# A change to a kernel

A Trainium2 kernel in Tile for eight cores. Each change is traced through the code before it is run; then its result is given, and at the end why.

## The inputs

From the reference program:

~~~python
kernel_name = 'mk_conv_seq_d2_conv_nchw192_r2_2932e1'
~~~

The reference program's inputs, by name, type and shape, before any split over the cores:

~~~text
x: bfloat16 [8, 96, 64, 64]
L0_conv_router_w: bfloat16 [4, 96]
L0_conv_router_b: bfloat16 [4]
L0_conv_fc1_w: bfloat16 [4, 192, 96]
L0_conv_fc1_b: bfloat16 [4, 192]
L0_conv_fc2_w: bfloat16 [4, 96, 192]
L0_conv_fc2_b: bfloat16 [4, 96]
L0_conv_scale: bfloat16 [1]
L1_conv_gamma: bfloat16 [96]
L1_conv_beta: bfloat16 [96]
L1_conv_W_in: bfloat16 [96, 384]
L1_conv_conv_w: bfloat16 [192, 4]
L1_conv_conv_b: bfloat16 [192]
L1_conv_W_xproj: bfloat16 [192, 38]
L1_conv_W_dt: bfloat16 [6, 192]
L1_conv_b_dt: bfloat16 [192]
L1_conv_A_log: bfloat16 [192, 16]
L1_conv_D: bfloat16 [192]
L1_conv_W_out: bfloat16 [192, 96]
~~~

## The kernel

This version passes the check below. Lines that stand in the diff are not repeated here, as marked.

~~~python
import concourse.bass as bass
import concourse.tile as tile
from concourse import mybir
from concourse.kernels.custom_comms.mesh import tile_mesh_allgather_device
BF = mybir.dt.bfloat16
F32 = mybir.dt.float32
ALU = mybir.AluOpType
AF = mybir.ActivationFunctionType
AX = mybir.AxisListType
L = 4096
C = 96
E = 4
HID = 192
DI = 192
NS = 16
T = 1024
NCH = L // T
def input_shard_spec():
    return {"x": (("core_a", "core_b", "hbm"), None, None, None)}
def kernel(tc, ins, outs):
    nc = tc.nc
    PS = bass.MemoryType.PSUM
    DR = bass.MemoryType.DRAM
    out = outs[0]
# ... lines 25 to 39 stand in the diff
        idb = cst.tile([128, 128], BF, name="idb")
        nc.vector.tensor_copy(idb[:], idf[:])
        xv = ins["x"][0].rearrange("c h w -> c (h w)")
# ... lines 43 to 50 stand in the diff
            for (k, r0, r1, e, h0) in ((3 * p, 0, 128, 2 * p, 0), (3 * p + 1, 0, 64, 2 * p, 128), (3 * p + 1, 64, 128, 2 * p + 1, 128), (3 * p + 2, 0, 128, 2 * p + 1, 0)):
                n = r1 - r0
                nc.scalar.dma_start(w1n[r0:r1, k, :], w1[e, h0:h0 + n, :])
                nc.scalar.dma_start(w2n[:, k, r0:r1], w2[e, :, h0:h0 + n])
                nc.gpsimd.dma_start(b1n[r0:r1, k:k + 1], b1v[e, h0:h0 + n, :])
        w1T = cst.tile([96, 6, 128], BF, name="w1T")
        w2T = cst.tile([128, 8, C], BF, name="w2T")
        nc.vector.memset(w2T[:], 0.0)
        for k in range(6):
            q = pst()
            mm(q[0:96, 0:128], w1n[:, k, :], idb[:])
            nc.scalar.copy(w1T[:, k, :], q[0:96, 0:128])
        for e in range(4):
            kf = 3 * (e // 2) + (0 if e % 2 == 0 else 2)
            kh = 3 * (e // 2) + 1
            q = pst()
            mm(q[:, 0:96], w2n[:, kf, :], idb[0:96, 0:96])
            nc.vector.tensor_copy(w2T[:, 2 * e, :], q[:, 0:96])
            q = pst()
            mm(q[:, 0:96], w2n[:, kh, :], idb[0:96, 0:96])
            s = slice(0, 64) if e % 2 == 0 else slice(64, 128)
            nc.vector.tensor_copy(w2T[s, 2 * e + 1, :], q[s, 0:96])
        b1f = cst.tile([128, 6], F32, name="b1f")
        nc.vector.tensor_copy(b1f[:], b1n[:])
        rwn = cst.tile([4, C], BF, name="rwn")
        nc.gpsimd.dma_start(rwn[:], ins["L0_conv_router_w"][:, :])
        rwT = cst.tile([96, 4], BF, name="rwT")
        q = pst()
        mm(q[0:96, 0:4], rwn[:], idb[0:4, 0:4])
        nc.vector.tensor_copy(rwT[:], q[0:96, 0:4])
        rbb = cst.tile([128, 4], BF, name="rbb")
        nc.gpsimd.dma_start(rbb[:], ins["L0_conv_router_b"][:].partition_broadcast(128))
        scb = cst.tile([128, 1], BF, name="scb")
        nc.gpsimd.dma_start(scb[:], ins["L0_conv_scale"][:].partition_broadcast(128))
        scf = cst.tile([128, 1], F32, name="scf")
        nc.vector.tensor_copy(scf[:], scb[:])
        b2r = cst.tile([1, 4 * C], BF, name="b2r")
        nc.gpsimd.dma_start(b2r[:], ins["L0_conv_fc2_b"][:, :].rearrange("e c -> (e c)").unsqueeze(0))
        ones = cst.tile([1, 128], BF, name="ones")
# ... lines 90 to 106 stand in the diff
                nc.gpsimd.dma_start(t[p0:p1, :], src[s0:s0 + p1 - p0].unsqueeze(1))
            f = cst.tile([128, 1], F32, name=name)
            nc.vector.tensor_copy(f[:], t[:])
            return f
        FR = ((0, 128, 0),)
        MR = ((0, 64, 128), (64, 128, 128))
        cbF = col("cbF", ins["L1_conv_conv_b"], FR)
        cbM = col("cbM", ins["L1_conv_conv_b"], MR)
        bdF = col("bdF", ins["L1_conv_b_dt"], FR)
        bdM = col("bdM", ins["L1_conv_b_dt"], MR)
        dF = col("dF", ins["L1_conv_D"], FR)
        dM = col("dM", ins["L1_conv_D"], MR)
        gmb = cst.tile([96, 2], BF, name="gmb")
        nc.gpsimd.dma_start(gmb[:, 0:1], ins["L1_conv_gamma"][:].unsqueeze(1))
        nc.gpsimd.dma_start(gmb[:, 1:2], ins["L1_conv_beta"][:].unsqueeze(1))
        gmf = cst.tile([96, 2], F32, name="gmf")
        nc.vector.tensor_copy(gmf[:], gmb[:])
        dgF = cst.tile([128, 128], BF, name="dgF")
        dgM = cst.tile([128, 128], BF, name="dgM")
        nc.vector.tensor_scalar(dgF[:], idf[:], dF[:], None, ALU.mult)
        nc.vector.tensor_scalar(dgM[:], idf[:], dM[:], None, ALU.mult)
        wx = ins["L1_conv_W_xproj"]
        wxF = cst.tile([128, 38], BF, name="wxF")
        nc.gpsimd.dma_start(wxF[:], wx[0:128, :])
        wxMf = cst.tile([128, 38], BF, name="wxMf")
        wxMr = cst.tile([128, 38], BF, name="wxMr")
        nc.vector.memset(wxMf[:], 0.0)
        nc.vector.memset(wxMr[:], 0.0)
        nc.gpsimd.dma_start(wxMf[0:64, :], wx[128:192, :])
        nc.gpsimd.dma_start(wxMr[64:128, :], wx[128:192, :])
        wdt = ins["L1_conv_W_dt"]
        wdF = cst.tile([6, 128], BF, name="wdF")
        nc.gpsimd.dma_start(wdF[:], wdt[:, 0:128])
        wdMf = cst.tile([6, 128], BF, name="wdMf")
        wdMr = cst.tile([6, 128], BF, name="wdMr")
        nc.vector.memset(wdMf[:], 0.0)
        nc.vector.memset(wdMr[:], 0.0)
        nc.gpsimd.dma_start(wdMf[:, 0:64], wdt[:, 128:192])
        nc.gpsimd.dma_start(wdMr[:, 64:128], wdt[:, 128:192])
        def negA(name, rows):
            t = cst.tile([128, NS], BF, name=name + "_b")
            for (p0, p1, s0) in rows:
                nc.gpsimd.dma_start(t[p0:p1, :], ins["L1_conv_A_log"][s0:s0 + p1 - p0, :])
            f = cst.tile([128, NS], F32, name=name)
            nc.scalar.activation(f[:], t[:], AF.Exp)
            nc.vector.tensor_scalar(f[:], f[:], -1.0, None, ALU.mult)
            return f
        AF_ = negA("AF", FR)
        AM_ = negA("AM", MR)
        dgA = {}
        for X, A_ in (("F", AF_), ("M", AM_)):
            t = cst.tile([128, NS, 128], BF, name="dgA" + X)
            for n in range(NS):
                nc.vector.tensor_scalar(t[:, n, :], idf[:], A_[:, n:n + 1], None, ALU.mult)
            dgA[X] = t
        dgA["R"] = dgA["F"]
        wo = ins["L1_conv_W_out"]
        woF = cst.tile([128, C], BF, name="woF")
        woM = cst.tile([64, C], BF, name="woM")
        nc.gpsimd.dma_start(woF[:], wo[0:128, :])
        nc.gpsimd.dma_start(woM[:], wo[128:192, :])
        nc.vector.tensor_scalar(woF[:], woF[:], 0.5, None, ALU.mult)
        nc.vector.tensor_scalar(woM[:], woM[:], 0.5, None, ALU.mult)
# ... lines 170 to 176 stand in the diff
        zd1 = dr.tile([64, L], BF, name="zd1")
        scr = {d: dr.tile([NCH, NS, T], BF, name="scr" + d) for d in "fr"}
# ... lines 179 to 269 stand in the diff
        def rv(i0, p, k):
# ... lines 271 to 457 stand in the diff
~~~

## The check

Each version is built for the chip and then run in the instruction-level simulator with its race detector on. The run must end, and the outputs must be finite and agree with the reference within bounds. A version can fail by a data race, a semaphore race, a deadlock, NaN or inf, wrong values, a read of memory that it has not written, or a refusal by the build. The simulator fills memory that was never written with NaN and refuses most reads of bytes that still belong to an earlier tile. Tile gives a tile its slot at its first write; tiles of one tag take their slots in the order in which the code first writes them, while other ready work may be reordered; a deadlock over slots is found when the kernel is built.

## Change 1, to the kernel above

~~~diff
--- before.py
+++ after.py
@@ -25,15 +25,17 @@
     from contextlib import ExitStack
     with ExitStack() as es:
         cst = es.enter_context(tc.tile_pool(name="cst", bufs=1))
-        wk = es.enter_context(tc.tile_pool(name="wk", bufs=2))
+        wk = es.enter_context(tc.tile_pool(name="wk", bufs=1))
         sc = es.enter_context(tc.tile_pool(name="sc", bufs=2))
         psm = es.enter_context(tc.tile_pool(name="psm", bufs=2, space=PS))
         psy = es.enter_context(tc.tile_pool(name="psy", bufs=1, space=PS))
         dr = es.enter_context(tc.tile_pool(name="dr", bufs=1, space=DR))
         def mm(o, l, r, start=True, stop=True):
             nc.tensor.matmul(o, lhsT=l, rhs=r, start=start, stop=stop)
-        def pst(shape=(128, 512)):
-            return psm.tile(list(shape), F32, name="mm", tag="mm")
+        def pst():
+            return psm.tile([128, 1024], F32, name="pt", tag="pt")
+        def lnexp():
+            nc.scalar.preload_act_table_set("natural_log_exp_and_others")
         idf = cst.tile([128, 128], F32, name="idf")
         nc.vector.memset(idf[:], 1.0)
         nc.gpsimd.affine_select(idf[:], idf[:], pattern=[[-1, 128]], compare_op=ALU.is_equal, fill=0.0, base=0, channel_multiplier=1)
@@ -43,8 +45,9 @@
         w1 = ins["L0_conv_fc1_w"]
         w2 = ins["L0_conv_fc2_w"]
         b1 = ins["L0_conv_fc1_b"]
-        w1n = cst.tile([128, 6, C], BF, name="w1n")
-        w2n = cst.tile([96, 6, 128], BF, name="w2n")
+        tmp = sc.tile([128, 4096], BF, name="ct", tag="ct", bufs=2)
+        w1n = tmp[:, 0:576].rearrange("p (k c) -> p k c", c=C)
+        w2n = tmp[0:96, 576:1344].rearrange("p (k c) -> p k c", c=128)
         b1n = cst.tile([128, 6], BF, name="b1n")
         b1v = b1[:, :].unsqueeze(2)
         for p in range(2):
@@ -90,17 +93,13 @@
         nc.vector.memset(ones[:], 1.0)
         win = cst.tile([96, 384], BF, name="win")
         nc.sync.dma_start(win[:], ins["L1_conv_W_in"][:, :])
-        cwb = cst.tile([96, 192, 4], BF, name="cwb")
-        nc.gpsimd.dma_start(cwb[:], ins["L1_conv_conv_w"][:, :].rearrange("e k -> (e k)").partition_broadcast(96))
+        cwb = tmp[0:96, 1344:2112].rearrange("p (e k) -> p e k", k=4)
+        nc.gpsimd.dma_start(tmp[0:96, 1344:2112], ins["L1_conv_conv_w"][:, :].rearrange("e k -> (e k)").partition_broadcast(96))
         wtF = cst.tile([96, 4, 128], BF, name="wtF")
-        wtMf = cst.tile([96, 4, 128], BF, name="wtMf")
-        wtMr = cst.tile([96, 4, 128], BF, name="wtMr")
-        nc.vector.memset(wtMf[:], 0.0)
-        nc.vector.memset(wtMr[:], 0.0)
+        wtM = cst.tile([96, 4, 64], BF, name="wtM")
         for k in range(4):
             nc.vector.tensor_tensor(wtF[:, k, :], win[:, 0:128], cwb[:, 0:128, k], ALU.mult)
-            nc.vector.tensor_tensor(wtMf[:, k, 0:64], win[:, 128:192], cwb[:, 128:192, k], ALU.mult)
-            nc.vector.tensor_tensor(wtMr[:, k, 64:128], win[:, 128:192], cwb[:, 128:192, k], ALU.mult)
+            nc.vector.tensor_tensor(wtM[:, k, :], win[:, 128:192], cwb[:, 128:192, k], ALU.mult)
         def col(name, src, bc_rows):
             t = cst.tile([128, 1], BF, name=name + "_b")
             for (p0, p1, s0) in bc_rows:
@@ -170,7 +169,8 @@
         xn = cst.tile([96, L + 6], BF, name="xn")
         nc.vector.memset(xn[:, 0:3], 0.0)
         nc.vector.memset(xn[:, L + 3:L + 6], 0.0)
-        yst = {X: cst.tile([128, L], BF, name="y" + X) for X in "FMR"}
+        yA = cst.tile([128, L], BF, name="yA")
+        yM = cst.tile([128, L], BF, name="yM")
         st = {X: cst.tile([128, NS], BF, name="st" + X) for X in "FMR"}
         x1d = dr.tile([128, L // 128, C], F32, name="x1d")
         zd0 = dr.tile([128, L], BF, name="zd0")
@@ -179,91 +179,117 @@
         dgd = {d: dr.tile([128, NS, 2, 4, 128], BF, name="dgd" + d) for d in "fr"}
         alls = dr.tile([8, 96, L], BF, name="alls")
         mined = dr.tile([96, L], BF, name="mined")
-        zt = sc.tile([128, 4, 2, 4, 128], BF, name="dg", tag="dg", bufs=3)
+        zt = sc.tile([128, 2, 2, 4, 128], BF, name="dg", tag="dg", bufs=6)
         nc.vector.memset(zt[:], 0.0)
         for d in "fr":
-            for g in range(4):
-                nc.sync.dma_start(dgd[d][:, 4 * g:4 * g + 4], zt[:])
-        def moe(c):
-            xs = wk.tile([96, T], BF, name="xs")
-            nc.sync.dma_start(xs[:], xv[:, c * T:(c + 1) * T])
-            x1T = wk.tile([128, 8, C], F32, name="x1T", bufs=1)
-            lg = pst()
-            lgv = lg[:, 0:32].rearrange("p (j e) -> p j e", e=4)
-            for j in range(8):
-                mm(lgv[:, j, :], xs[:, j * 128:j * 128 + 128], rwT[:])
-            l = wk.tile([128, 8, 4], F32, name="l")
-            nc.vector.tensor_tensor(l[:], lgv, rbb[:].unsqueeze(1).broadcast_to([128, 8, 4]), ALU.add)
-            m = wk.tile([128, 6, 8], F32, name="m")
-            tt = nc.vector.tensor_tensor
-            tt(m[:, 0], l[:, :, 0], l[:, :, 1], ALU.max)
-            tt(m[:, 1], l[:, :, 0], l[:, :, 1], ALU.min)
-            tt(m[:, 2], l[:, :, 2], l[:, :, 3], ALU.max)
-            tt(m[:, 3], l[:, :, 2], l[:, :, 3], ALU.min)
-            tt(m[:, 4], m[:, 0], m[:, 2], ALU.max)
-            tt(m[:, 5], m[:, 0], m[:, 2], ALU.min)
-            tt(m[:, 1], m[:, 1], m[:, 3], ALU.max)
-            tt(m[:, 5], m[:, 5], m[:, 1], ALU.max)
-            g = wk.tile([128, 8, 4], F32, name="g")
-            d = wk.tile([128, 8, 4], F32, name="d")
-            tt(m[:, 4], m[:, 4], m[:, 5], ALU.add)
-            nc.vector.scalar_tensor_tensor(d[:], m[:, 4].unsqueeze(2).broadcast_to([128, 8, 4]), -0.5, l[:], ALU.mult, ALU.add)
-            nc.scalar.activation(d[:], d[:], AF.Tanh)
-            nc.vector.tensor_scalar(d[:], d[:], 0.5, 0.5, ALU.mult, ALU.add)
-            tt(g[:], l[:], m[:, 5].unsqueeze(2).broadcast_to([128, 8, 4]), ALU.is_ge)
-            tt(g[:], g[:], d[:], ALU.mult)
-            nc.vector.tensor_scalar(g[:], g[:], scf[:], None, ALU.mult)
-            st6 = wk.tile([128, 8, 6], F32, name="st6")
-            mv = wk.tile([128, 8, 2], F32, name="mv")
-            for hf in range(2):
-                hid = wk.tile([128, 6, 512], BF, name="hid", bufs=1)
+            for g in range(8):
+                nc.sync.dma_start(dgd[d][:, 2 * g:2 * g + 2], zt[:])
+        tt = nc.vector.tensor_tensor
+        def moe_pieces(c):
+            S = {}
+            def p0():
+                xs = wk.tile([96, T], BF, name="xs")
+                nc.sync.dma_start(xs[:], xv[:, c * T:(c + 1) * T])
+                S["xs"] = xs
+                lg = pst()
+                lgv = lg[:, 0:32].rearrange("p (j e) -> p j e", e=4)
+                for j in range(8):
+                    mm(lgv[:, j, :], xs[:, j * 128:j * 128 + 128], rwT[:])
+                l = wk.tile([128, 8, 4], F32, name="l")
+                tt(l[:], lgv, rbb[:].unsqueeze(1).broadcast_to([128, 8, 4]), ALU.add)
+                m = wk.tile([128, 6, 8], F32, name="m")
+                tt(m[:, 0], l[:, :, 0], l[:, :, 1], ALU.max)
+                tt(m[:, 1], l[:, :, 0], l[:, :, 1], ALU.min)
+                tt(m[:, 2], l[:, :, 2], l[:, :, 3], ALU.max)
+                tt(m[:, 3], l[:, :, 2], l[:, :, 3], ALU.min)
+                tt(m[:, 4], m[:, 0], m[:, 2], ALU.max)
+                tt(m[:, 5], m[:, 0], m[:, 2], ALU.min)
+                tt(m[:, 1], m[:, 1], m[:, 3], ALU.max)
+                tt(m[:, 5], m[:, 5], m[:, 1], ALU.max)
+                g = wk.tile([128, 8, 4], F32, name="g")
+                d = wk.tile([128, 8, 4], F32, name="d")
+                tt(m[:, 4], m[:, 4], m[:, 5], ALU.add)
+                nc.vector.scalar_tensor_tensor(d[:], m[:, 4].unsqueeze(2).broadcast_to([128, 8, 4]), -0.5, l[:], ALU.mult, ALU.add)
+                tt(g[:], l[:], m[:, 5].unsqueeze(2).broadcast_to([128, 8, 4]), ALU.is_ge)
+                nc.vector.tensor_scalar(g[:], g[:], scf[:], 0.5, ALU.mult, ALU.mult)
+                hid = wk.tile([128, 6, T], BF, name="hid", tag="hid")
+                S["hid"], S["g"] = hid, g
                 for k in range(6):
                     q = pst()
-                    mm(q[:], w1T[:, k, :], xs[:, hf * 512:hf * 512 + 512])
+                    for hf in range(2):
+                        mm(q[:, hf * 512:hf * 512 + 512], w1T[:, k, :], xs[:, hf * 512:hf * 512 + 512])
                     nc.scalar.activation(hid[:, k, :], q[:], AF.Gelu, bias=b1f[:, k:k + 1])
-                for jh in range(4):
-                    j = hf * 4 + jh
+                nc.scalar.activation(d[:], d[:], AF.Tanh)
+                lnexp()
+                nc.vector.scalar_tensor_tensor(g[:], d[:], 1.0, g[:], ALU.add, ALU.mult)
+            def p1():
+                xs, hid, g = S["xs"], S["hid"], S["g"]
+                x1T = wk.tile([128, 8, C], F32, name="x1T")
+                mv = wk.tile([128, 8, 2], F32, name="mv")
+                st6 = wk.tile([128, 8, 6], F32, name="st6")
+                S["x1T"], S["mv"] = x1T, mv
+                for hf in range(2):
+                    ygs = []
+                    for jp in range(2):
+                        q = pst()
+                        for jh in range(2):
+                            j = hf * 4 + jp * 2 + jh
+                            b = jh * 512
+                            js = slice(j * 128, j * 128 + 128)
+                            mm(q[:, b:b + 384], ones[:], b2r[:], True, False)
+                            for e in range(4):
+                                kf = 3 * (e // 2) + (0 if e % 2 == 0 else 2)
+                                kh = 3 * (e // 2) + 1
+                                o = q[:, b + e * 96:b + e * 96 + 96]
+                                mm(o, hid[:, kf, js], w2T[:, 2 * e, :], False, False)
+                                mm(o, hid[:, kh, js], w2T[:, 2 * e + 1, :], False, e == 3)
+                        for jh in range(2):
+                            j = hf * 4 + jp * 2 + jh
+                            b = jh * 512
+                            yg = wk.tile([128, 4, C], BF, name="yg", bufs=4)
+                            tt(yg[:], q[:, b:b + 384].rearrange("p (e c) -> p e c", c=C), g[:, j, :].unsqueeze(2).broadcast_to([128, 4, C]), ALU.mult)
+                            ygs.append(yg)
                     q = pst()
-                    mm(q[:, 384:480], xs[:, j * 128:j * 128 + 128], idb[0:96, 0:96])
-                    mm(q[:, 0:384], ones[:], b2r[:], True, False)
-                    for e in range(4):
-                        kf = 3 * (e // 2) + (0 if e % 2 == 0 else 2)
-                        kh = 3 * (e // 2) + 1
-                        o = q[:, e * 96:e * 96 + 96]
-                        mm(o, hid[:, kf, jh * 128:jh * 128 + 128], w2T[:, 2 * e, :], False, False)
-                        mm(o, hid[:, kh, jh * 128:jh * 128 + 128], w2T[:, 2 * e + 1, :], False, e == 3)
-                    acc = x1T[:, j, :]
-                    nc.vector.tensor_copy(acc, q[:, 384:480])
-                    for e in range(4):
-                        nc.vector.scalar_tensor_tensor(acc, q[:, e * 96:e * 96 + 96], g[:, j, e:e + 1], acc, ALU.mult, ALU.add)
-                    nc.vector.bn_stats(st6[:, j, :], acc)
-                    nc.vector.bn_aggr(mv[:, j, :], st6[:, j, :])
-            nc.sync.dma_start(x1d[:, c * 8:c * 8 + 8, :], x1T[:])
-            rs = wk.tile([128, 8, 2], F32, name="rs")
-            nc.vector.tensor_scalar(rs[:, :, 0], mv[:, :, 1], 1e-5, None, ALU.add)
-            nc.scalar.activation(rs[:, :, 0], rs[:, :, 0], AF.Sqrt)
-            nc.vector.reciprocal(rs[:, :, 0], rs[:, :, 0])
-            nc.vector.scalar_tensor_tensor(rs[:, :, 1], mv[:, :, 0], -1.0, rs[:, :, 0], ALU.mult, ALU.mult)
-            for jj in range(2):
+                    for jj in range(4):
+                        j = hf * 4 + jj
+                        o = q[:, jj * 96:jj * 96 + 96]
+                        mm(o, xs[:, j * 128:j * 128 + 128], idb[0:96, 0:96], True, False)
+                        for e in range(4):
+                            mm(o, idb[:], ygs[jj][:, e, :], False, e == 3)
+                    nc.scalar.copy(x1T[:, hf * 4:hf * 4 + 4, :].rearrange("p j c -> p (j c)"), q[:, 0:384])
+                    for jj in range(4):
+                        j = hf * 4 + jj
+                        nc.vector.bn_stats(st6[:, j, :], q[:, jj * 96:jj * 96 + 96])
+                        nc.vector.bn_aggr(mv[:, j, :], st6[:, j, :])
+                nc.sync.dma_start(x1d[:, c * 8:c * 8 + 8, :], x1T[:])
+            def p2():
+                x1T, mv = S["x1T"], S["mv"]
+                rs = wk.tile([128, 8, 2], F32, name="rs")
+                nc.vector.tensor_scalar(rs[:, :, 0], mv[:, :, 1], 1e-5, None, ALU.add)
+                nc.scalar.activation(rs[:, :, 0], rs[:, :, 0], AF.Ln)
+                nc.scalar.activation(rs[:, :, 0], rs[:, :, 0], AF.Exp, scale=-0.5)
+                nc.vector.scalar_tensor_tensor(rs[:, :, 1], mv[:, :, 0], -1.0, rs[:, :, 0], ALU.mult, ALU.mult)
                 q = pst()
-                for j in range(4 * jj, 4 * jj + 4):
+                for j in range(8):
                     xh = wk.tile([128, C], BF, name="xh", bufs=4)
                     nc.vector.tensor_scalar(xh[:], x1T[:, j, :], rs[:, j, 0:1], rs[:, j, 1:2], ALU.mult, ALU.add)
-                    mm(q[0:96, (j % 4) * 128:(j % 4) * 128 + 128], xh[:], idb[:])
-                nc.vector.tensor_scalar(xn[:, 3 + c * T + jj * 512:3 + c * T + jj * 512 + 512], q[0:96, :], gmf[:, 0:1], gmf[:, 1:2], ALU.mult, ALU.add)
+                    mm(q[0:96, j * 128:j * 128 + 128], xh[:], idb[:])
+                nc.vector.tensor_scalar(xn[:, 3 + c * T:3 + c * T + T], q[0:96, :], gmf[:, 0:1], gmf[:, 1:2], ALU.mult, ALU.add)
+            return [p0, p1, p2]
         def zproj(c):
+            s0 = c * T
+            q = pst()
             for hf in range(2):
-                s0 = c * T + hf * 512
-                q = pst()
-                mm(q[:], win[:, 192:320], xn[:, 3 + s0:3 + s0 + 512])
-                z = wk.tile([128, 512], BF, name="z0")
-                nc.scalar.activation(z[:], q[:], AF.Silu)
-                nc.sync.dma_start(zd0[:, s0:s0 + 512], z[:])
-                q = pst()
-                mm(q[0:64, :], win[:, 320:384], xn[:, 3 + s0:3 + s0 + 512])
-                z = wk.tile([64, 512], BF, name="z1")
-                nc.scalar.activation(z[:], q[0:64, :], AF.Silu)
-                nc.sync.dma_start(zd1[:, s0:s0 + 512], z[:])
+                mm(q[:, hf * 512:hf * 512 + 512], win[:, 192:320], xn[:, 3 + s0 + hf * 512:3 + s0 + hf * 512 + 512])
+            z = wk.tile([128, T], BF, name="zo0")
+            nc.scalar.activation(z[:], q[:], AF.Silu)
+            nc.sync.dma_start(zd0[:, s0:s0 + T], z[:])
+            q = pst()
+            for hf in range(2):
+                mm(q[0:64, hf * 512:hf * 512 + 512], win[:, 320:384], xn[:, 3 + s0 + hf * 512:3 + s0 + hf * 512 + 512])
+            z = wk.tile([64, T], BF, name="zo1")
+            nc.scalar.activation(z[:], q[0:64, :], AF.Silu)
+            nc.sync.dma_start(zd1[:, s0:s0 + T], z[:])
         def fw(i0, p, k):
             s = i0 + p + k
             return xn[:, s:s + 1023:2]
@@ -271,187 +297,321 @@
             s = 3 + (L - 1 - i0 - p) + 3 - k
             e = s - 1023
             return xn[:, s:(e if e >= 0 else None):-2]
-        def prep(i):
-            R = {}
+        PB = {"F": 1, "M": 1, "R": 2}
+        def prep_pieces(i, R, zch=()):
             i0 = i * T
-            for X in "FRM":
-                R["xr" + X] = wk.tile([128, 2, 512], BF, name="xr" + X, bufs=1)
-                R["dts" + X] = wk.tile([128, 512], F32, name="dts" + X, bufs=1)
-                R["dte" + X] = wk.tile([128, 512], BF, name="dte" + X, bufs=1)
-                R["dto" + X] = wk.tile([128, 512], BF, name="dto" + X, bufs=1)
-                R["uT" + X] = wk.tile([128, 2, 4, 128], BF, name="uT" + X, bufs=1)
-            for X in "FRM":
-                for p in range(2):
+            db = {}
+            def p0():
+                for X in "FRM":
+                    R["xr" + X] = wk.tile([128, 2, 512], BF, name="xr" + X, bufs=PB[X])
                     q = pst()
-                    for k in range(4):
-                        if X == "M":
-                            mm(q[:], wtMf[:, k, :], fw(i0, p, k), k == 0, False)
-                            mm(q[:], wtMr[:, k, :], rv(i0, p, k), False, k == 3)
-                        else:
-                            mm(q[:], wtF[:, k, :], (fw if X == "F" else rv)(i0, p, k), k == 0, k == 3)
-                    nc.scalar.activation(R["xr" + X][:, p, :], q[:], AF.Silu, bias=(cbM if X == "M" else cbF)[:])
-            db = {}
-            for d, X, w in (("f", "F", wxMf), ("r", "R", wxMr)):
-                xr, xm = R["xr" + X], R["xrM"]
-                db[d] = wk.tile([38, 2, 512], BF, name="db" + d, bufs=1)
-                for p in range(2):
+                    for p in range(2):
+                        ps = slice(p * 512, p * 512 + 512)
+                        for k in range(4):
+                            if X == "M":
+                                mm(q[0:64, ps], wtM[:, k, :], fw(i0, p, k), k == 0, k == 3)
+                                mm(q[64:128, ps], wtM[:, k, :], rv(i0, p, k), k == 0, k == 3)
+                            else:
+                                mm(q[:, ps], wtF[:, k, :], (fw if X == "F" else rv)(i0, p, k), k == 0, k == 3)
+                    nc.scalar.activation(R["xr" + X][:].rearrange("p a b -> p (a b)"), q[:], AF.Silu, bias=(cbM if X == "M" else cbF)[:])
+                for c in zch:
+                    zproj(c)
+                lnexp()
+            def p1():
+                for d, X, w in (("f", "F", wxMf), ("r", "R", wxMr)):
+                    xr, xm = R["xr" + X], R["xrM"]
+                    db[d] = wk.tile([38, 2, 512], BF, name="db" + d)
                     q = pst()
-                    mm(q[0:38, :], wxF[:], xr[:, p, :], True, False)
-                    mm(q[0:38, :], w[:], xm[:, p, :], False, True)
-                    nc.vector.tensor_copy(db[d][:, p, :], q[0:38, :])
-                nc.sync.dma_start(scr[d][i], db[d][22:38, :, :].rearrange("n p j -> n (p j)"))
+                    for p in range(2):
+                        ps = slice(p * 512, p * 512 + 512)
+                        mm(q[0:38, ps], wxF[:], xr[:, p, :], True, False)
+                        mm(q[0:38, ps], w[:], xm[:, p, :], False, True)
+                    nc.vector.tensor_copy(db[d][:].rearrange("p a b -> p (a b)"), q[0:38, :])
+                    nc.sync.dma_start(scr[d][i], db[d][22:38, :, :].rearrange("n p j -> n (p j)"))
+                    q = pst()
+                    for blk in range(4):
+                        bs = slice(blk * 128, blk * 128 + 128)
+                        mm(q[:, blk * 32:blk * 32 + 32], xr[:, 0, bs], wxF[:, 6:38], True, False)
+                        mm(q[:, blk * 32:blk * 32 + 32], xm[:, 0, bs], w[:, 6:38], False, True)
+                    bt = wk.tile([128, 4, 32], BF, name="bt")
+                    nc.vector.tensor_copy(bt[:].rearrange("p a b -> p (a b)"), q[:, 0:128])
+                    cb = wk.tile([128, 4, 16], F32, name="cb")
+                    tt(cb[:], bt[:, :, 0:16], bt[:, :, 16:32], ALU.mult)
+                    cs = wk.tile([128, 4], F32, name="cs")
+                    nc.vector.tensor_reduce(cs[:], cb[:], axis=AX.X, op=ALU.add)
+                    dc = wk.tile([128, 4, 128], BF, name="dc" + d, bufs=2 if d == "r" else 1)
+                    for blk in range(4):
+                        nc.vector.tensor_scalar(dc[:, blk, :], idb[:], cs[:, blk:blk + 1], None, ALU.mult)
+                    R["dc" + d] = dc
+            def scat(d):
                 for p in range(2):
                     for blk in range(4):
                         base = dgd[d][0, 0, p, blk, 0:1]
                         dst = bass.AP(base.tensor, base.offset, [[1024, NS], [NS * 1024 + 1, 128]])
                         nc.sync.dma_start(dst, db[d][6:22, p, blk * 128:blk * 128 + 128])
+            us = {}
+            def p2():
+                dts = {}
+                for X in "FMR":
+                    dt = wk.tile([128, 2, 512], F32, name="dt", bufs=1)
+                    dts[X] = dt
+                    q = pst()
+                    for p in range(2):
+                        ps = slice(p * 512, p * 512 + 512)
+                        if X == "M":
+                            mm(q[:, ps], wdMf[:], db["f"][0:6, p, :], True, False)
+                            mm(q[:, ps], wdMr[:], db["r"][0:6, p, :], False, True)
+                        else:
+                            mm(q[:, ps], wdF[:], db["f" if X == "F" else "r"][0:6, p, :])
+                    nc.scalar.activation(dt[:].rearrange("p a b -> p (a b)"), q[:], AF.Softplus, bias=(bdM if X == "M" else bdF)[:])
+                    R["dts" + X] = wk.tile([128, 512], F32, name="dts" + X, bufs=PB[X])
+                    R["dte" + X] = wk.tile([128, 512], BF, name="dte" + X, bufs=PB[X])
+                    R["dto" + X] = wk.tile([128, 512], BF, name="dto" + X, bufs=PB[X])
+                    u = wk.tile([128, 2, 512], BF, name="u", bufs=3)
+                    us[X] = u
+                    tt(u[:], dt[:], R["xr" + X][:], ALU.mult)
+                    nc.gpsimd.tensor_tensor(R["dts" + X][:], dt[:, 0, :], dt[:, 1, :], ALU.add)
+                    nc.gpsimd.tensor_copy(R["dto" + X][:], dt[:, 1, :])
+                    nc.gpsimd.tensor_copy(R["dte" + X][:], dt[:, 0, :])
+                lnexp()
+            def p3():
+                for X in "FMR":
+                    R["uT" + X] = wk.tile([128, 2, 4, 128], BF, name="uT" + X, bufs=PB[X])
+                    q = pst()
+                    for p in range(2):
+                        for blk in range(4):
+                            bs = slice(blk * 128, blk * 128 + 128)
+                            mm(q[:, p * 512 + blk * 128:p * 512 + blk * 128 + 128], us[X][:, p, bs], idb[:])
+                    nc.scalar.copy(R["uT" + X][:].rearrange("p a b c -> p (a b c)"), q[:])
+            return p0, p1, (lambda: scat("f")), p2, p3, (lambda: scat("r"))
+        def fin(c, hf):
+            s0 = c * T + hf * 512
+            s = slice(s0, s0 + 512)
+            e = L - 1 - s0 - 512
+            r = slice(L - 1 - s0, e if e >= 0 else None, -1)
+            fb = wk.tile([128, 6 * T], BF, name="hid", tag="hid")
+            x1 = fb[:, 0:768].bitcast(F32).rearrange("p (j c) -> p j c", c=C)
+            nc.sync.dma_start(x1, x1d[:, s0 // 128:s0 // 128 + 4, :])
+            z0 = fb[0:128, 1024:1536]
+            nc.sync.dma_start(z0, zd0[:, s])
+            z1 = fb[0:64, 1536:2048]
+            nc.sync.dma_start(z1, zd1[:, s])
+            g0 = fb[0:128, 2048:2560]
+            tt(g0, yA[:, s], z0, ALU.mult)
+            q = pst()
+            mm(q[0:64, 0:512], idb[:, 0:64], yM[:, s], True, False)
+            mm(q[0:64, 0:512], idb[:, 64:128], yM[:, r], False, True)
+            g1 = fb[0:64, 2560:3072]
+            tt(g1, q[0:64, 0:512], z1, ALU.mult)
+            q = pst()
+            mm(q[0:96, 0:512], woF[:], g0, True, False)
+            mm(q[0:96, 0:512], woM[:], g1, False, False)
+            for j in range(4):
+                mm(q[0:96, j * 128:j * 128 + 128], x1[:, j, :], idf[:], False, j == 3)
+            oc = fb[0:96, 3072:3584]
+            nc.scalar.copy(oc, q[0:96, 0:512])
+            nc.sync.dma_start(mined[:, s], oc)
+        RES = [dict() for _ in range(NCH)]
+        G = [(X, i, g) for i in range(NCH) for X in "FMR" for g in range(4)]
+        NG = len(G)
+        B = [dict() for _ in range(NG)]
+        def parts(X):
+            return ((0, 128, "f"),) if X == "F" else ((0, 128, "r"),) if X == "R" else ((0, 64, "f"), (64, 128, "r"))
+        def ld_dg(t, hh):
+            if t >= NG:
+                return
+            X, i, g = G[t]
+            for (p0, p1, d) in parts(X):
+                w = sc.tile([128, 2, 2, 4, 128], BF, name="dg", tag="dg", bufs=6)
+                nc.sync.dma_start(w[:], dgd[d][:, 4 * g + 2 * hh:4 * g + 2 * hh + 2])
+                B[t]["dg", d, hh] = w
+        def ld_ct(t):
+            if t < 0 or t >= NG:
+                return
+            X, i, g = G[t]
+            ct = sc.tile([128, 4, 2, 512], BF, name="ct", tag="ct", bufs=2)
+            for (p0, p1, d) in parts(X):
+                nc.sync.dma_start(ct[p0:p1].rearrange("p a b c -> p (a b c)"), scr[d][i, 4 * g:4 * g + 4, :].rearrange("n t -> (n t)").partition_broadcast(p1 - p0))
+            B[t]["ct"] = ct
+        def psT(t):
+            if t >= NG:
+                return
+            X, i, g = G[t]
+            R = RES[i]
+            gT = sc.tile([128, 4, 4, 128], BF, name="gT", bufs=2)
+            B[t]["gT"] = gT
+            for b2 in range(2):
                 q = pst()
+                for b in range(2):
+                    blk = 2 * b2 + b
+                    mm(q[:, b * 512:b * 512 + 512], R["dto" + X][:, blk * 128:blk * 128 + 128], dgA[X][:, 4 * g:4 * g + 4, :].rearrange("p a b -> p (a b)"))
+                nc.scalar.activation(gT[:, 2 * b2:2 * b2 + 2].rearrange("p a b c -> p (a b c)"), q[:], AF.Exp)
+        def M1(t):
+            if t >= NG:
+                return
+            X, i, g = G[t]
+            gT = B[t]["gT"]
+            tt(gT[:], gT[:], RES[i]["uT" + X][:, 0].unsqueeze(2).broadcast_to([128, 4, 4, 128]), ALU.mult)
+        def psA(t):
+            if t >= NG:
+                return
+            X, i, g = G[t]
+            R = RES[i]
+            ae = sc.tile([128, 4, 512], BF, name="ae", bufs=3)
+            B[t]["ae"] = ae
+            A_ = AM_ if X == "M" else AF_
+            for k2 in range(2):
+                for k in (2 * k2, 2 * k2 + 1):
+                    P = sc.tile([128, 512], F32, name="P", bufs=6)
+                    nc.scalar.activation(P[:], R["dts" + X][:], AF.Exp, scale=A_[:, 4 * g + k:4 * g + k + 1])
+                    B[t]["P", k] = P
+                q = pst()
+                for k in range(2):
+                    mm(q[:, k * 512:k * 512 + 512], dgA[X][:, 4 * g + 2 * k2 + k, :], R["dte" + X][:])
+                nc.scalar.activation(ae[:, 2 * k2:2 * k2 + 2].rearrange("p a b -> p (a b)"), q[:], AF.Exp)
+        def bprime(t, k):
+            if t >= NG:
+                return
+            X, i, g = G[t]
+            uT, gT = RES[i]["uT" + X], B[t]["gT"]
+            bp = psm.tile([128, 512], F32, name="bp", tag="bp")
+            B[t]["bp", k] = bp
+            for blk in range(4):
+                bs = slice(blk * 128, blk * 128 + 128)
+                for (p0, p1, d) in parts(X):
+                    w = B[t]["dg", d, k // 2]
+                    mm(bp[p0:p1, bs], gT[:, blk, k, p0:p1], w[:, k % 2, 0, blk, :], True, False)
+                for (p0, p1, d) in parts(X):
+                    w = B[t]["dg", d, k // 2]
+                    mm(bp[p0:p1, bs], uT[:, 1, blk, p0:p1], w[:, k % 2, 1, blk, :], False, True)
+        def scan(t, k):
+            X, i, g = G[t]
+            n = 4 * g + k
+            nc.vector.tensor_tensor_scan(B[t]["h"][:, k, 1:513], B[t]["P", k][:], B[t]["bp", k][:], 0.0 if i == 0 else st[X][:, n:n + 1], ALU.mult, ALU.add)
+        def yflush(t):
+            if t < 0:
+                return
+            X, i, g = G[t]
+            R = RES[i]
+            if g == 0:
+                yp = psy.tile([128, 2, 512], F32, name="yp", tag="yp")
+                B[t]["yp"] = yp
+                for p in range(2):
+                    mm(yp[:, p, :], (dgM if X == "M" else dgF)[:], R["xr" + X][:, p, :], True, False)
                 for blk in range(4):
                     bs = slice(blk * 128, blk * 128 + 128)
-                    mm(q[:, blk * 32:blk * 32 + 32], xr[:, 0, bs], wxF[:, 6:38], True, False)
-                    mm(q[:, blk * 32:blk * 32 + 32], xm[:, 0, bs], w[:, 6:38], False, True)
-                bt = wk.tile([128, 4, 32], BF, name="bt")
-                nc.vector.tensor_copy(bt[:].rearrange("p a b -> p (a b)"), q[:, 0:128])
-                cb = wk.tile([128, 4, 16], F32, name="cb")
-                nc.vector.tensor_tensor(cb[:], bt[:, :, 0:16], bt[:, :, 16:32], ALU.mult)
-                cs = wk.tile([128, 4], F32, name="cs")
-                nc.vector.tensor_reduce(cs[:], cb[:], axis=AX.X, op=ALU.add)
-                dc = wk.tile([128, 4, 128], BF, name="dc" + d, bufs=1)
-                for blk in range(4):
-                    nc.vector.tensor_scalar(dc[:, blk, :], idb[:], cs[:, blk:blk + 1], None, ALU.mult)
-                R["dc" + d] = dc
-            for X in "FRM":
-                dt = wk.tile([128, 2, 512], F32, name="dt")
-                for p in range(2):
-                    q = pst()
-                    if X == "M":
-                        mm(q[:], wdMf[:], db["f"][0:6, p, :], True, False)
-                        mm(q[:], wdMr[:], db["r"][0:6, p, :], False, True)
-                    else:
-                        mm(q[:], wdF[:], db["f" if X == "F" else "r"][0:6, p, :])
-                    nc.scalar.activation(dt[:, p, :], q[:], AF.Softplus, bias=(bdM if X == "M" else bdF)[:])
-                u = wk.tile([128, 2, 512], BF, name="u")
-                nc.vector.tensor_tensor(u[:], dt[:], R["xr" + X][:], ALU.mult)
-                nc.vector.tensor_tensor(R["dts" + X][:], dt[:, 0, :], dt[:, 1, :], ALU.add)
-                nc.gpsimd.tensor_copy(R["dte" + X][:], dt[:, 0, :])
-                nc.gpsimd.tensor_copy(R["dto" + X][:], dt[:, 1, :])
-                for p in range(2):
-                    q = pst()
-                    for blk in range(4):
-                        bs = slice(blk * 128, blk * 128 + 128)
-                        mm(q[:, bs], u[:, p, bs], idb[:])
-                    nc.scalar.copy(R["uT" + X][:, p].rearrange("p a b -> p (a b)"), q[:])
-            return R
-        def unit(X, i, R):
-            AX_ = AM_ if X == "M" else AF_
-            dA = dgA[X]
-            uT = R["uT" + X]
-            parts = ((0, 128, "f"),) if X == "F" else ((0, 128, "r"),) if X == "R" else ((0, 64, "f"), (64, 128, "r"))
-            yp = psy.tile([128, 2, 512], F32, name="yp", tag="yp")
-            for g in range(4):
-                ng = slice(4 * g, 4 * g + 4)
-                dgt = {}
-                ct = sc.tile([128, 4, 2, 512], BF, name="ct")
-                for (p0, p1, d) in parts:
-                    t = sc.tile([128, 4, 2, 4, 128], BF, name="dg", tag="dg", bufs=3)
-                    nc.sync.dma_start(t[:], dgd[d][:, ng])
-                    dgt[d] = t
-                    nc.sync.dma_start(ct[p0:p1].rearrange("p a b c -> p (a b c)"), scr[d][i, ng, :].rearrange("n t -> (n t)").partition_broadcast(p1 - p0))
-                gT = sc.tile([128, 4, 4, 128], BF, name="gT")
-                for blk in range(4):
-                    q = psm.tile([128, 512], F32, name="pt", tag="pt")
-                    mm(q[:], R["dto" + X][:, blk * 128:blk * 128 + 128], dA[:, ng, :].rearrange("p a b -> p (a b)"))
-                    nc.scalar.activation(gT[:, blk].rearrange("p a b -> p (a b)"), q[:], AF.Exp)
-                nc.vector.tensor_tensor(gT[:], gT[:], uT[:, 0].unsqueeze(2).broadcast_to([128, 4, 4, 128]), ALU.mult)
-                h = sc.tile([128, 4, 514], BF, name="h")
-                ae = sc.tile([128, 4, 512], BF, name="ae")
+                    for (p0, p1, d) in parts(X):
+                        mm(yp[p0:p1, 0, bs], R["uT" + X][:, 0, blk, p0:p1], R["dc" + d][:, blk, :], False, False)
+                if X != "M" and i >= 2:
+                    for p in range(2):
+                        if X == "F":
+                            rhs = yA[:, i * T + p:i * T + p + 1023:2]
+                        else:
+                            s = L - 1 - i * T - p
+                            e = s - 1023
+                            rhs = yA[:, s:(e if e >= 0 else None):-2]
+                        mm(yp[:, p, :], idb[:], rhs, False, False)
+            else:
+                yp = B[t - 1]["yp"]
+                B[t]["yp"] = yp
+            for k in range(4):
+                last = g == 3 and k == 3
+                mm(yp[:, 0, :], idb[:], B[t]["ae"][:, k, :], False, last)
+                mm(yp[:, 1, :], idb[:], B[t]["hc"][:, k, :], False, last)
+            if g == 3:
+                if X == "M":
+                    nc.scalar.copy(yM[:, i * T:(i + 1) * T].rearrange("p (j t) -> p t j", t=2), yp[:])
+                elif X == "F":
+                    nc.scalar.copy(yA[:, i * T:(i + 1) * T].rearrange("p (j t) -> p t j", t=2), yp[:])
+                else:
+                    s = L - 1 - i * T
+                    e = s - T
+                    nc.scalar.copy(yA[:, s:(e if e >= 0 else None):-1].rearrange("p (j t) -> p t j", t=2), yp[:])
+        def poolstuff(t):
+            if t < 0 or t >= NG:
+                return
+            X, i, g = G[t]
+            b = B[t]
+            if i < NCH - 1:
+                nc.gpsimd.tensor_copy(st[X][:, 4 * g:4 * g + 4], b["h"][:, :, 512])
+            hc = sc.tile([128, 4, 512], BF, name="hc", bufs=2)
+            b["hc"] = hc
+            ke = b["kd"]
+            nc.gpsimd.tensor_tensor(hc[:], b["h"][:, :, 1:513], b["ct"][:, :, 1, :], ALU.mult)
+            nc.gpsimd.tensor_tensor(b["ae"][:, 0:ke], b["ae"][:, 0:ke], b["ct"][:, 0:ke, 0, :], ALU.mult)
+        def step(t, fill, kd):
+            ld_ct(t)
+            ld_dg(t + 1, 0)
+            psT(t + 1)
+            yflush(t - 2)
+            live = 0 <= t < NG
+            if live:
+                X, i, g = G[t]
+                h = sc.tile([128, 4, 514], BF, name="h", bufs=2)
+                B[t]["h"] = h
+                B[t]["kd"] = kd
                 if i == 0:
                     nc.gpsimd.memset(h[:, :, 0:1], 0.0)
                 else:
-                    nc.gpsimd.tensor_copy(h[:, :, 0], st[X][:, ng])
-                for k in range(4):
-                    n = 4 * g + k
-                    bp = psm.tile([128, 512], F32, name="bp", tag="bp")
-                    for (p0, p1, d) in parts:
-                        for blk in range(4):
-                            bs = slice(blk * 128, blk * 128 + 128)
-                            mm(bp[p0:p1, bs], gT[:, blk, k, p0:p1], dgt[d][:, k, 0, blk, :], True, False)
-                            mm(bp[p0:p1, bs], uT[:, 1, blk, p0:p1], dgt[d][:, k, 1, blk, :], False, True)
-                    q = psm.tile([128, 512], F32, name="pt", tag="pt")
-                    mm(q[:], dA[:, n, :], R["dte" + X][:])
-                    nc.scalar.activation(ae[:, k, :], q[:], AF.Exp)
-                    P = sc.tile([128, 512], F32, name="P", bufs=4)
-                    nc.scalar.activation(P[:], R["dts" + X][:], AF.Exp, scale=AX_[:, n:n + 1])
-                    nc.vector.tensor_tensor_scan(h[:, k, 1:513], P[:], bp[:], 0.0 if i == 0 else st[X][:, n:n + 1], ALU.mult, ALU.add)
-                hc = sc.tile([128, 4, 512], BF, name="hc")
-                nc.vector.tensor_tensor(ae[:], ae[:], h[:, :, 0:512], ALU.mult)
-                if i < NCH - 1:
-                    nc.gpsimd.tensor_copy(st[X][:, ng], h[:, :, 512])
-                nc.gpsimd.tensor_tensor(hc[:], h[:, :, 1:513], ct[:, :, 1, :], ALU.mult)
-                nc.gpsimd.tensor_tensor(ae[:], ae[:], ct[:, :, 0, :], ALU.mult)
-                for k in range(4):
-                    n = 4 * g + k
-                    mm(yp[:, 0, :], idb[:], ae[:, k, :], n == 0, False)
-                    mm(yp[:, 1, :], idb[:], hc[:, k, :], n == 0, False)
-            dg = dgM if X == "M" else dgF
-            for (p0, p1, d) in parts:
-                for blk in range(4):
-                    bs = slice(blk * 128, blk * 128 + 128)
-                    mm(yp[p0:p1, 0, bs], uT[:, 0, blk, p0:p1], R["dc" + d][:, blk, :], False, False)
-            for p in range(2):
-                mm(yp[:, p, :], dg[:], R["xr" + X][:, p, :], False, True)
-            nc.scalar.copy(yst[X][:, i * T:(i + 1) * T].rearrange("p (j t) -> p t j", t=2), yp[:])
-        def fin(c):
-            for hf in range(2):
-                s0 = c * T + hf * 512
-                s = slice(s0, s0 + 512)
-                e = L - 1 - s0 - 512
-                r = slice(L - 1 - s0, e if e >= 0 else None, -1)
-                x1 = wk.tile([128, 4, C], F32, name="x1")
-                nc.sync.dma_start(x1[:], x1d[:, s0 // 128:s0 // 128 + 4, :])
-                z0 = wk.tile([128, 512], BF, name="z0")
-                nc.sync.dma_start(z0[:], zd0[:, s])
-                z1 = wk.tile([64, 512], BF, name="z1")
-                nc.sync.dma_start(z1[:], zd1[:, s])
-                q = pst()
-                mm(q[:], idb[:], yst["F"][:, s], True, False)
-                mm(q[:], idb[:], yst["R"][:, r], False, True)
-                g0 = wk.tile([128, 512], BF, name="g0")
-                nc.vector.tensor_tensor(g0[:], q[:], z0[:], ALU.mult)
-                q = pst()
-                mm(q[0:64, :], idb[:, 0:64], yst["M"][:, s], True, False)
-                mm(q[0:64, :], idb[:, 64:128], yst["M"][:, r], False, True)
-                g1 = wk.tile([64, 512], BF, name="g1")
-                nc.vector.tensor_tensor(g1[:], q[0:64, :], z1[:], ALU.mult)
-                q = pst()
-                mm(q[0:96, :], woF[:], g0[:], True, False)
-                mm(q[0:96, :], woM[:], g1[:], False, False)
-                for j in range(4):
-                    mm(q[0:96, j * 128:j * 128 + 128], x1[:, j, :], idf[:], False, j == 3)
-                oc = wk.tile([96, 512], BF, name="oc")
-                nc.scalar.copy(oc[:], q[0:96, :])
-                nc.sync.dma_start(mined[:, s], oc[:])
-        moe(0)
-        moe(3)
-        pr = prep(0)
-        for i in range(NCH):
-            unit("F", i, pr)
-            if i == 0:
-                zproj(0)
-                zproj(3)
-                moe(1)
-                moe(2)
-                zproj(1)
-                zproj(2)
-            unit("M", i, pr)
-            if i == 3:
-                fin(3)
-            unit("R", i, pr)
-            if i == 2:
-                fin(1)
-                fin(2)
-            pr = prep(i + 1) if i < NCH - 1 else None
-        fin(0)
+                    nc.gpsimd.tensor_copy(h[:, :, 0], st[X][:, 4 * g:4 * g + 4])
+            poolstuff(t - 1)
+            if live:
+                scan(t, 0)
+                scan(t, 1)
+                bprime(t, 2)
+            M1(t + 1)
+            if live:
+                scan(t, 2)
+                bprime(t, 3)
+            psA(t + 1)
+            if live:
+                scan(t, 3)
+                ae = B[t]["ae"]
+                tt(ae[:], ae[:], h[:, :, 0:512], ALU.mult)
+                if kd < 4:
+                    tt(ae[:, kd:4], ae[:, kd:4], B[t]["ct"][:, kd:4, 0, :], ALU.mult)
+            ld_dg(t + 1, 1)
+            for f in fill:
+                f()
+            bprime(t + 1, 0)
+            bprime(t + 1, 1)
+        FILL = {}
+        def at(t, *fs):
+            FILL.setdefault(t, []).extend(fs)
+        m1, m2 = moe_pieces(1), moe_pieces(2)
+        at(0, m1[0])
+        at(1, m1[1])
+        at(2, m1[2])
+        at(3, m2[0])
+        at(4, m2[1])
+        at(5, m2[2])
+        for i in range(1, NCH):
+            p0, p1, sf, p2, p3, sr = prep_pieces(i, RES[i], {1: (0, 3), 2: (1, 2), 3: ()}[i])
+            b0 = 12 * (i - 1)
+            at(b0 + 7, p0)
+            at(b0 + 8, p1, sf)
+            at(b0 + 9, p2)
+            at(b0 + 10, p3)
+            at(b0 + 11, sr)
+        at(34, lambda: fin(2, 0))
+        at(35, lambda: fin(2, 1))
+        at(38, lambda: fin(1, 0))
+        at(39, lambda: fin(1, 1))
+        at(46, lambda: fin(3, 0))
+        at(47, lambda: fin(3, 1))
+        EN = mybir.EngineType
+        with tc.manual_schedule(engines={EN.PE, EN.Activation, EN.DVE, EN.Pool}):
+            for c in (0, 3):
+                for f in moe_pieces(c):
+                    f()
+            p0, p1, sf, p2, p3, sr = prep_pieces(0, RES[0])
+            for f in (p0, p1, sf, sr, p2, p3):
+                f()
+            for t in range(-1, NG + 2):
+                f = FILL.get(t, [])
+                step(t, f, 4 if f else 3)
+            fin(0, 0)
+            fin(0, 1)
         tile_mesh_allgather_device(tc, alls[:, :, :], mined[:, :], replica_groups=[list(range(8))])
         for r in range(8):
             nc.sync.dma_start(out[r].rearrange("c h w -> c (h w)"), alls[r])
~~~

### Trace

1. Hunks in order.
- Pools: `wk` bufs 2 to 1; `pst()` becomes [128,1024] F32, tag `pt`; `lnexp()` is added.
- Weights: `w1n`, `w2n`, `cwb` become views of `tmp`, tag `ct`; `wtMf`/`wtMr` become `wtM` [96,4,64].
- `yst` (three) becomes `yA`, `yM`.
- `dg` tiles are halved, bufs 6; `moe` becomes pieces with Ln/Exp in place of Sqrt; `zproj` is widened.
- `prep`, `unit`, `fin` become pieces, a step pipeline over 48 groups, and a manual schedule of PE, Activation, DVE and Pool.

2. PSUM. `pt` is 4096 B, two banks, times 2 = 4. `bp` is one bank times 2 = 2. `yp` is two banks. The total is 8 of 8. Every matmul covers at most 512 columns and none straddles a bank (offsets 0 and 512). This closes.

3. SBUF, bytes per partition, small tiles rounded to 32.
- `cst`: small weights about 7552, columns and parameters 448, dg 512, wx 288, wd 768, A 192, dgA 8192, wo 384, xn 8224, yA+yM 16384, st 96: 43040.
- `wk`: xs and gates 2624, hid 12288, x1T 3072, mv/st6 256, yg 3072, rs 64, xh 768, zo 4096, xr 8192, db 4096, bt/cb/cs 544, dc 3072, dt 4096, dts 8192, dte+dto 8192, u 6144, uT 8192: 76960.
- `sc`: ct 16384, dg 24576, gT 8192, ae 12288, P 12288, h 8256, hc 8192: 90176.
- Sum 210176, against about 208 KiB as the Trainium skill gives it. It fits by about 2,600. The same count for the old code gives about 212256, so the limit agrees.

4. `tmp` views. `w1n` takes columns 0:576, `w2n` 576:1344, `cwb` 1344:2112 (192*4 = 768). The four-row loop writes all 128 rows of k = 0..5, so `mm(..., w1n[:, k, :], idb[:])` reads nothing unwritten. `ld_ct(0)` takes the other slot and `ld_ct(1)` waits for the setup reads of `tmp`. Closed.

5. Router. The old gate is 0.5*tanh+0.5. The new code gives `g = is_ge*scf*0.5`, then `(d+1)*g`: equal. Ln, then Exp with scale -0.5, gives (var+eps)^-0.5. In `p1` each 512-column bank opens with `b2r`, start True, then accumulates. The mixing bank opens each 96-column group with `xs`, adds four `yg`, and only then opens the next. A later start clears bits and not data, and earlier groups are finished. ACT's copy and `bn_stats` read one bank, but Tile serializes same-bank pairs across engines. `yg` needs four per `hf` and has bufs 4.

6. Convolution M: does interleaving starts on q[0:64] and q[64:128] break a group? The Trainium skill states that bits clear per bank and written quadrants. The halves occupy quadrants 0-1 and 2-3, so neither start touches the other. The same holds in `bprime`, where both True starts precede both accumulations. Closed.

7. Single-buffered `prep` results. For i+1, relative to b0: `p0` at 7 rewrites xrF and xrM; the last xrM read is `yflush(4)` at step 6. `p1` at 8 rewrites dcf, also last read at step 6. `p2` at 9 rewrites dts/dte/dto of M; `psA(7)` ran at step 6 and `psT(7)` too. `p3` at 10 rewrites uTM; `bprime(7,3)` ran at step 7. R has two slots for each of these, `dcr` included. The next F group, 12, is first needed in step 11: dtoF from 9 and uTF from 10. Closed.

8. Diagonal DRAM buffer `dgd`, one per direction. `scat("f")` at 8 follows the last M load, `ld_dg(7,1)` at step 6. `scat("r")` at 11 follows `ld_dg(11,1)` at step 10, and R data is next read by `ld_dg(16,0)` at 15. The first F load is at step 11, after `scat("f")`. Closed.

9. Slots within a step, as a possible deadlock under fixed order.
- `bp`: `bprime(t,2)` needs the slot of k=0, freed by `scan(t,0)` just before it; `bprime(t,3)` needs `scan(t,1)`; `bprime(t+1,0)` and `(t+1,1)` need scans 2 and 3, before them.
- `P`, 6: `P(t+1,3)` replaces `P(t,1)`, already scanned.
- `ae`, 3: `psA(t+1)` replaces `ae(t-2)`, consumed by `yflush(t-2)` at the step's start.
- `h`, 2: h(t) replaces h(t-2), finished by `poolstuff(t-2)` in step t-1. `hc`, `gT` and `ct` likewise.
- `dg`, 6, M at four per group: `(t+1,hh0)` replaces `(t-1,hh1)`, last used in step t-1; `(t+1,hh1)` replaces `(t,hh0)`, used by `bprime(t,1)` in step t-1.
- `yp`, 1: a g==0 flush comes after the previous unit's copy.
Every release lies earlier in program order, so no cycle is visible.

10. Ends. At t=-1 only psT(0), M1(0), psA(0), the loads and bprime(0,0..1) act. `poolstuff(47)` runs at t=48 and `yflush(47)` at t=49; the range ends at 49. `kd` is set before `poolstuff`; Pool scales 0:kd and DVE kd:4 of `ae`, so each k is scaled once.

11. `yA` merging. F0 writes chunk 0, R0 chunk 3, F1 chunk 1, R1 chunk 2. For i=2, F adds chunk 2 (R1) and R adds chunk 1 (F1); for i=3, F adds chunk 3 and R chunk 0. `yflush(23)` at step 25 precedes `yflush(24)` at 26. Reverse index for i=3, p=1: s=1022, e=-1 becomes None, 512 elements; for p=0, 1023 down to 1. The final copy's s=1023 also ends in None. yp[:,p,j] maps to 2j+p in both directions. Correct.

12. `fin`. fin(2) at 34: M2 is flushed at step 33, F2 at 29. fin(1) at 38: R2 is flushed at 37. fin(3) at 46: M3 at 45. fin(0) follows R3's flush at 49. z chunks 0,3 come at step 7 and 1,2 at 19. The `hid` slices are disjoint: 0:768, 1024:1536, 1536:2048, 2048:2560, 2560:3072, 3072:3584. No moe piece runs after step 5, so tag `hid` is free.

13. Normalised input: prep 1 at step 7 reads chunks 0..3, and `m2[2]` wrote chunk 2 at step 5. Prep 0 needs only chunks 0 and 3 and the zero pads: fw ends at column 1026 and rv starts at 4101 of 4102. Closed.

14. Operand legality: Pool gets only SBUF tiles (`dt`, `ae`, `ct`, `h`). DVE `g1` has one PSUM input. `preload_act_table_set` and `manual_schedule` are builder calls whose bodies are not printed; no verdict rests on them.

15. No fault is found. The riskiest new access is the single `yA` accumulator read back, closed by `if X != "M" and i >= 2` together with the flush order of steps 25 and 26. The remaining risk is the small SBUF margin and the unseen builder calls. The forecast is a pass.

Verdict before the run: it passes the check (chance of passing: 77 in 100).

### Result

The version passed the check.

## Why change 1 passed

A near version produced NaN or inf:

~~~text
concourse.bass_interp.WorkerFailure: Worker process crashed during simulation: 2 (exit code 1), 3 (exit code 1), 4 (exit code 1), 6 (exit code 1), 7 (exit code 1), 8 (exit code 1)
Worker 2 raised bass_rust.NonfiniteError: scrr_333 has 524288 nan elements, 100%
(The other workers' errors are in this exception's `raised`, and on stderr.)
~~~

From that version to this one:

~~~diff
--- before.py
+++ after.py
@@ -427,5 +427,5 @@
                 B[t]["dg", d, hh] = w
         def ld_ct(t):
-            if t >= NG:
+            if t < 0 or t >= NG:
                 return
             X, i, g = G[t]
~~~

The easiest place to break is the pipeline's warm-up trip. `for t in range(-1, NG + 2)` calls `step(-1, ...)`, and its first line is `ld_ct(t)`. Only `if t < 0 or t >= NG:` stops that call.

Without `t < 0`, Python takes `G[-1]`, the last of 48 entries: X "R", i 3, g 3. The load then broadcasts `scr["r"][3, 12:16, :]`. Those rows are written by `p1` of `prep_pieces(3)`, placed at 24 + 8 = step 32; before the loop only `prep_pieces(0)` has run. The tile has never been written there, and the simulator fills such memory with NaN.

The message fits: `scrr_333` is the tile named `"scr" + d` with d "r", and 4 × 1024 elements to 128 partitions make 524288, 100% of them NaN. The message names the buffer; that `ld_ct(-1)` is the reader follows from the code and the one-line difference.

The real trips are safe: `ld_ct(12)` reads rows that `p1` writes at step 8, and `ld_ct(47)` rows from step 32. The rule on unwritten memory is the checker's. By the code, nothing uses the stray tile: `B[47]["ct"]` is replaced at step 47 before any use (near version on a chip: not run). The old `unit` loaded `ct` only after its `prep` was traced.

The trace in hindsight. Step 10 came closest to the deciding line: it runs t=-1 by hand and lists "the loads", but it never says that `ld_ct(-1)` returns, nor that `G[-1]` would otherwise be taken. Step 15 ranked the `yA` read-back as the riskiest access; the near version shows that the warm-up index was a sharper one, so the pass was reached without its main protection being named.

The recounts hold: 43040 + 76960 + 90176 = 210176, which leaves about 2,600 below about 212,800, and 8 PSUM banks. The pass settles the doubt about the SBUF margin, and the doubt about the unseen builder calls of step 14 for this check only.

To carry over. When a loop is turned into a software pipeline with a warm-up trip at t=-1, run that trip through every helper that indexes a Python list with t: a negative index picks the last group instead of failing, and loads a buffer not yet written.
